# A change to a kernel

A Trainium2 kernel in raw Bass. Each change is traced through the code before it is run; then its result is given, and at the end why.

## The kernel

This version passes the check below. Parts that the changes do not touch are left out, as marked.

~~~python
import concourse.bass as bass
from concourse import mybir
from contextlib import ExitStack
F32 = mybir.dt.float32
BF16 = mybir.dt.bfloat16
F32R = mybir.dt.float32r
I32 = mybir.dt.int32
ALU = mybir.AluOpType
ACT = mybir.ActivationFunctionType
X_AXIS = mybir.AxisListType.X
P = 128
B, S, D = 8, 256, 256
NT = B * S // P
FT = D // P
# ... lines 15 to 18 left out
P_RING = 4
NH, XD = 16, 16
N_TXT, N_IMG = 1344, 257
NKEY = N_TXT + N_IMG
KT_TILES = -(-NKEY // P)
LAST = NKEY - (KT_TILES - 1) * P
MIX = N_TXT // P
HALF = N_TXT - MIX * P
# ... lines 27 to 31 left out
MAX_CHUNKS = [(0, MAXN), (MAXN, MAXN), (2 * MAXN, MAXN), (N_TXT, N_IMG)]
UNITS = 4 * 2 * len(MAX_CHUNKS)
XP_RING = 4
CHUNKS = [(0, 2), (2, 4), (4, 6), (6, 8), (8, 10), (10, 11), (11, 13)]
NCH = len(CHUNKS)
# ... lines 37 to 50 left out
CONTEXT_EVENTS = [e for j, (t0, t1) in enumerate(CHUNKS) for e in [("ct", j)] + [("kv", t) for t in range(t0, t1)]]
# ... lines 52 to 56 left out
def with_squares(events):
    return [x for e in events for x in [e] + (squares(e) if e[0] in ("q", "kv") else [])]
def attention_events(tail, prep, early):
# ... lines 60 to 62 left out
    used = set()
# ... lines 64 to 116 left out
    ev = []
    for s in range(XSTEP):
# ... lines 119 to 127 left out
        if s == 0:
            ev += [("vc", 0, KT_TILES - 2), ("vc", 0, KT_TILES - 1)]
        if prep and s - 3 * KT_TILES - 2 >= 0:
            ev.append(("vc", 1, s - 3 * KT_TILES - 2))
        ev += end[s] + late[s]
    if prep:
# ... lines 134 to 140 stand in the diff
        ev += [("kt", j), ("k2", j)]
    ev += [("k2", NCH), ("qp", 0), ("kq", 0), ("ctx",)] + [("kq", g) for g in range(1, NG)] + [("ln", 2)]
    early = with_squares(early_events())
    for u in range(UNITS):
        ev.append(("mx", NG, u))
# ... lines 146 to 150 left out
MISC = ("xT", "q", "ct", "kv", "qt", "kt", "mpost", "otr", "atr", "oproj")
TURNS = {
    "first": first_events(),
    "head": attention_events(tail=False, prep=True, early=True),
    "body": attention_events(tail=True, prep=True, early=True),
    "near": attention_events(tail=True, prep=True, early=False),
# ... lines 157 to 163 stand in the diff
        if name == turn:
            break
# ... lines 166 to 178 stand in the diff
    with ctx:
        def sb(name, shape, dt=F32, stack=ctx):
            return stack.enter_context(nc.sbuf_tensor(name, shape, dt))
        def sem(name):
            return ctx.enter_context(nc.semaphore(name))
        X = sb("X", [P, NT, D])
        ident = sb("ident", [P, P])
        identb = sb("identb", [P, P], BF16)
        stats = sb("stats", [P, NT, 6])
        meanvar = sb("meanvar", [P, NT, 2])
        rstd = sb("rstd", [P, NT])
        newton_v = sb("newton_v", [P, NT])
        newton_t = sb("newton_t", [P, NT])
        newton_i = sb("newton_i", [P, NT], I32)
# ... lines 193 to 198 stand in the diff
            wq = sb("wq", [P, FT, HQ * HD], stack=sa)
            wk = sb("wk", [P, FT, HKV * HD], stack=sa)
            wv = sb("wv", [P, FT, HKV * HD], stack=sa)
            wo = sb("wo", [P, HQ, D], stack=sa)
            QT = sb("QT", [P, NBLK, HQ, WIN], stack=sa)
            KT = sb("KT", [P, HKV, S], stack=sa)
            VT = sb("VT", [P, HKV, S], stack=sa)
            V = sb("V", [P, 3, HKV * HD], stack=sa)
            PA = sb("PA", [P, P_RING, 512], stack=sa)
            PT = sb("PT", [P, 2, 512], stack=sa)
            OT = sb("OT", [P, HQ, S], stack=sa)
            maskf = sb("maskf", [P, 3, P], stack=sa)
            mask = sb("mask", [P, 3, 4, P], BF16, stack=sa)
            rowmax = sb("rowmax", [P, P_RING, 4], stack=sa)
            negmax = sb("negmax", [P, P_RING, 4], stack=sa)
# ... lines 214 to 238 stand in the diff
            kindf = PX[0:2, :, :, :].rearrange("p a b n -> p (a b n)")[:, 0:NKEY]
            kind = kp[0:2, 0, 0, :]
            Osb = sb("Osb", [P, 2, S], stack=sbk)
            attn = sb("attn", [P, 2, D], stack=sbk)
            attnT = sb("attnT", [P, FT, S], stack=sbk)
            junk = sb("junk", [P, D], stack=sbk)
            oproj = sb("oproj", [P, 2, D], stack=sbk)
            sumsq = sb("sumsq", [P, KT_TILES + 2], stack=sbk)
            kq_rstd = sb("kq_rstd", [P, KT_TILES + 2], stack=sbk)
            xmax = sb("xmax", [P, 2, 4, 4], stack=sbk)
            m8 = sb("m8", [P, 2, 2, 4], stack=sbk)
            mneg = sb("mneg", [P, 2, 8], stack=sbk)
# ... lines 251 to 256 stand in the diff
            wr = sb("wr", [P, FT, E], stack=sc)
            tri = sb("tri", [P, E, E], stack=sc)
            w3 = sb("w3", [P, 2, 3, FT, F], stack=sc)
            w3p = sb("w3p", [P, 2, 2, 3, FT, F], F32R, stack=sc)
            logit = sb("logit", [P, NT, E], stack=sc)
            prob = sb("prob", [P, NT, E], stack=sc)
# ... lines 263 to 281 left out
        a_kv_evac = sem("a_kv_evac")
# ... lines 283 to 288 left out
        a_turned = sem("a_turned")
        a_pt = sem("a_pt")
# ... lines 291 to 304 stand in the diff
        rms_step = sem("rms_step")
        scaled = sem("scaled")
# ... lines 307 to 338 left out
        A_KV_EVAC = 9
        A_KV = 7
        CTX_DMAS = 4
        KQ = 16 * 2 * len(PARTS)
# ... lines 343 to 348 stand in the diff
                count[0] += 1
                ins.then_inc(chain, 1)
                eng.wait_ge(chain, count[0])
            return link
        def inverse_root(eng, k, src, scale, eps, n, result):
# ... lines 354 to 356 left out
            if k == 1:
                return eng.tensor_single_scalar(newton_i[:, 0:n], v.bitcast(I32), 1, ALU.logical_shift_right)
            if k == 2:
                return eng.tensor_scalar(newton_y[:, 0:n], newton_i[:, 0:n], -1.0, float(0x5F3759DF), ALU.mult, ALU.add)
            if k % 3 == 0:
                return eng.scalar_tensor_tensor(out=t, in0=y, scalar=-0.5, in1=y, op0=ALU.mult, op1=ALU.mult)
            if k % 3 == 1:
# ... lines 364 to 376 stand in the diff
            for k in range(RMS_OPS):
                link(inverse_root(eng, k, meanvar[:, :, 1], 1.0, LN_EPS, NT, rstd[:, :]))
            eng.sem_clear(chain)
        def norm_rows(eng, dst):
            for t in range(NT):
                ins = eng.tensor_scalar(dst[:, t, :], X[:, t, :], meanvar[:, t, 0:1], rstd[:, t:t + 1],
                                        ALU.subtract, ALU.mult)
                if t % 2:
                    ins.then_inc(xn_ready, 1)
        @block.sync
        def _(sp):
            for i in range(4):
                sp.dma_start(X[:, 4 * i:4 * i + 4, :],
                             x_flat[512 * i:512 * i + 512, :].rearrange("(t p) d -> p t d", p=P)).then_inc(load_x[i], 16)
            sp.dma_start(ident[:, :], a["c_ident"]).then_inc(load_const, 16)
            sp.dma_start(maskf[:, :, :], a["c_mask"]).then_inc(load_const, 16)
# ... lines 393 to 399 stand in the diff
            for i, s in enumerate(("", "_img")):
                sp.dma_start(xkv_w[i][:, :, 0:D], wt(f"wT_k{s}")).then_inc(load_b, 16)
                sp.dma_start(xkv_w[i][:, :, D:2 * D], wt(f"wT_v{s}")).then_inc(load_b, 16)
                sp.dma_start(xkv_b[i][:, 0:D], a[f"L0_xattn_k{s}_b"].partition_broadcast(P)).then_inc(load_b, 16)
                sp.dma_start(xkv_b[i][:, D:2 * D], a[f"L0_xattn_v{s}_b"].partition_broadcast(P)).then_inc(load_b, 16)
            sp.dma_start(xo_w[:, :, :], wt("wT_o")).then_inc(load_b, 16)
            sp.dma_start(xq_b[:, :], a["L0_xattn_q_b"].partition_broadcast(P)).then_inc(load_b, 16)
            sp.dma_start(xo_b[:, :], a["L0_xattn_o_b"].partition_broadcast(P)).then_inc(load_b, 16)
            for i, n in enumerate(("q", "k", "k_img")):
# ... lines 409 to 415 stand in the diff
                sp.dma_start(ctxk[:, 0:MIX, :],
                             cc[N_IMG:N_IMG + MIX * P, :].rearrange("(t p) d -> p t d", p=P)).then_inc(ctx_loaded, 16)
                sp.dma_start(ctxk[0:HALF, MIX, :], cc[N_IMG + MIX * P:NKEY, :]).then_inc(ctx_loaded, 16)
                sp.dma_start(ctxk[HALF:P, MIX, :], cc[0:P - HALF, :]).then_inc(ctx_loaded, 16)
                sp.dma_start(ctxk[:, MIX + 1, :], cc[P - HALF:2 * P - HALF, :]).then_inc(ctx_loaded, 16)
                sp.dma_start(ctxk[0:LAST, MIX + 2, :], cc[2 * P - HALF:N_IMG, :]).then_inc(ctx_loaded, 16)
# ... lines 422 to 432 stand in the diff
                    elif e[0] in ("qp", "kq"):
                        g = e[1]
                        sp.wait_ge(split_done, (NCH + 1) * c + 1 if e[0] == "qp" else (NCH + 1) * (c + 1))
                        sp.sem_inc(gone_ahead, 1)
                        if name != "first":
                            sp.wait_ge(st_made, XSTEP * b + KT_TILES * (g + 1))
# ... lines 439 to 442 left out
                        for i, (pk, pq) in enumerate(PARTS):
                            if e[0] == "kq":
                                sp.dma_start(KS[16 * i:16 * i + 16, g, :, :],
                                             kp[64 * r:64 * r + 64, pk, half, :]).then_inc(kq_loaded[g], 16)
                            if g or e[0] == "qp":
                                sp.dma_start(QS[16 * i:16 * i + 16, g, :, :],
                                             qp[64 * r:64 * r + 64, pq, half, :]).then_inc(kq_loaded[g], 16)
                    elif e[0] == "mpost":
                        g = e[1]
# ... lines 452 to 457 stand in the diff
                for h in range(4):
                    sp.dma_start(KS[KROWS:KROWS + 2, g, h, :], kind).then_inc(kind_rows, 16)
            turn("first", -1)
            turn("head", 0)
            with sp.Fori(1, B - 2) as b:
# ... lines 463 to 465 left out
            sp.wait_ge(x_added, B)
            sp.dma_start(wr[:, :, :], a["L0_ffn_Wr"].rearrange("(f p) n -> p f n", p=P)).then_inc(load_r, 16)
            sp.dma_start(tri[:, :, :], a["c_tri"]).then_inc(load_r, 16)
            def load_expert(e, i):
                for j, n in enumerate(("L0_ffn_Wg", "L0_ffn_Wu", "L0_ffn_Wd")):
                    sp.dma_start(w3[:, i, j, :, :],
                                 a[n][bass.ds(e, 1)].rearrange("o (f p) n -> p (o f) n", p=P)).then_inc(load_w[i], 16)
# ... lines 473 to 479 left out
            for g in range(TG):
                sp.wait_ge(c_down_evac, 2 + 2 * (TG * (E - 1) + g + 1))
                sp.dma_start(out_flat[512 * g:512 * g + 512, :].rearrange("(t p) d -> p t d", p=P),
                             X[:, 4 * g:4 * g + 4, :]).then_inc(stored, 16)
            sp.wait_ge(stored, 16 * TG)
        @block.tensor
        def _(pe):
# ... lines 487 to 498 left out
            pe.wait_ge(xt_ready, NT // 2)
            pe.wait_ge(load_qkv, 48)
            pe.wait_ge(const_ready, 1)
            with pe.Fori(0, B) as b:
# ... lines 503 to 507 left out
                def kv_heads(k):
                    w = wk if k < 2 else wv
                    pe.wait_ge(a_kv_evac, 1 + A_KV_EVAC * b + k)
# ... lines 511 to 518 left out
                def v_turn(t):
                    pe.wait_ge(a_kv_evac, 1 + A_KV_EVAC * b + 4 + 2 * t)
# ... lines 521 to 531 left out
                def scores(i):
                    blk, j = divmod(i, 2)
                    if i < 2:
                        pe.wait_ge(a_kv_evac, 1 + A_KV_EVAC * b + 4)
# ... lines 536 to 560 left out
                def values(i):
                    blk, j = divmod(i, 2)
                    if i == 0:
                        pe.wait_ge(a_kv_evac, 1 + A_KV_EVAC * b + 8)
# ... lines 565 to 579 left out
                pe.wait_ge(a_kv_evac, 1 + A_KV_EVAC * b + 8)
                pe.wait_ge(a_o_evac, 2 + NSTEP * (b + 1))
                for t in range(2):
                    for h in range(HQ):
# ... lines 584 to 601 stand in the diff
                        kn = key_count(t)
                        if t == 0:
# ... lines 604 to 609 left out
                    elif kind_ == "mx":
                        g, u = arg
                        h, r = divmod(u, 8)
                        qt, ch = divmod(r, 4)
                        k0, kn = MAX_CHUNKS[ch]
# ... lines 615 to 617 left out
                        pe.matmul(SM[u % 2][:, 0:kn], QS[0:KROWS, g % NG, h, qt * P:(qt + 1) * P],
                                  KS[0:KROWS, g % NG, h, k0:k0 + kn], start=True, stop=True).then_inc(smax_made, 1)
                    elif kind_ == "pv":
# ... lines 621 to 623 left out
                        kn = key_count(t)
                        pe.wait_ge(exp_done, 2 + XSTEP * bb + s + 1)
                        if g == 0:
                            pe.wait_ge(v_copied, (KT_TILES + 1) * bb + v_slots(t)[-1] + 1)
# ... lines 628 to 636 left out
                    elif kind_ == "otr":
                        bb, g = b + arg[0], arg[1]
                        pe.wait_ge(o_evac, 1 + NG * bb + g + 1)
                        for kd in range(2):
# ... lines 641 to 678 stand in the diff
                            pe.wait_ge(ctx_loaded, 80 * (b + arg[0] + 1))
                        for f in range(FT):
                            for i, t in enumerate(range(*CHUNKS[j])):
                                kn = key_count(t)
# ... lines 683 to 704 stand in the diff
                        t0, t1 = CHUNKS[j]
                        for f in range(FT):
                            for t in range(t0, t1):
# ... lines 708 to 715 stand in the diff
            turn("near", B - 2)
            turn("foot", B - 1)
            turn("last", B)
            turn_all(XN3, NT // 2)
            pe.wait_ge(xt_ready, NT)
# ... lines 721 to 761 left out
        def _(act):
# ... lines 763 to 765 left out
            def move_all(dst, count0, done):
                for i in range(NT // 2):
                    act.wait_ge(xt_made, count0 + i + 1)
                    act.activation(dst[:, :, 256 * i:256 * (i + 1)], bank[i % 2][:, :].rearrange("p (f n) -> p f n", f=FT),
                                   ACT.Copy).then_inc(done, 1)
            move_all(XT, 0, xt_ready)
            with act.Fori(0, B) as b:
                for k in range(8):
                    act.wait_ge(a_q, 8 * b + k + 1)
                    act.activation(QT[:, :, 2 * k:2 * k + 2, :].rearrange("p b h q -> p h b q"),
                                   bank[2][:, :].rearrange("p (h b q) -> p h b q", h=2, b=NBLK),
                                   ACT.Copy).then_inc(a_q_evac, 1)
                for i in range(NSTEP + 2):
                    if i < NSTEP:
                        act.wait_ge(a_negmax, NSTEP * b + i + 1)
                        act.wait_ge(a_turned, NSTEP * b + i + 1)
                        for q in range(4):
                            ins = act.activation(PA[:, i % P_RING, q * P:(q + 1) * P], pair[0][:, i % 2, q * P:(q + 1) * P],
                                                 ACT.Exp, bias=negmax[:, i % P_RING, q:q + 1], scale=1.0 / HD,
                                                 accum_out=rowsum[:, i % P_RING, q:q + 1])
                        ins.then_inc(a_exp, 1)
                    if i >= 2:
                        k = i - 2
# ... lines 789 to 808 stand in the diff
                        act.wait_ge(st_made, XSTEP * b + s + 1)
                        act.wait_ge(pv_done, XSTEP * b + s + 1)
                        act.activation(PX[0:kn, s % XP_RING, :, :], ST[s % 2][0:kn, :, :], ACT.Exp,
                                       scale=float(XD) ** -0.5).then_inc(exp_done, 1)
                    elif kind_ == "oev":
                        bb, g = b + arg[0], arg[1]
                        act.wait_ge(pv_done, XP_RING + XSTEP * bb + KT_TILES * (g + 1))
                        act.wait_ge(attn_part, NG * bb + g)
# ... lines 817 to 831 stand in the diff
                            segs = [(0, 0, S)]
                            k0, dst, part = 0, qw, qp
                            for g in range(NG):
                                act.wait_ge(kq_loaded[g], KQ * c)
                        else:
# ... lines 837 to 841 left out
                            act.wait_ge(split_done, (NCH + 1) * c + (j if j >= 2 else 0))
                            dst, part = kw[:, j % 2, :, :], kp
                        todo = [(w, s0, s1, f, o) for w, s0, s1 in segs for f in range(FT) for o in range(2)]
# ... lines 845 to 851 stand in the diff
                        if j == 0:
                            act.activation(qp[:, 1, :, :], qw[:, :, :], ACT.Copy).then_inc(k2_done, 1)
                        else:
                            k0 = CHUNKS[j - 1][0] * P
                            k1 = min(CHUNKS[j - 1][1] * P, NKEY)
                            act.activation(kp[:, 1, :, k0:k1], kw[:, (j - 1) % 2, :, 0:k1 - k0], ACT.Copy).then_inc(k2_done, 1)
                    if kind_ == "sq":
# ... lines 859 to 870 stand in the diff
                            act.activation(Vc[r0:r1, v, :, 0:XD], Vn[r0:r1, t, :].rearrange("p (h d) -> p h d", d=XD),
                                           ACT.Copy).then_inc(v_copied, 1)
            turn("first", -1)
            turn("head", 0)
            with act.Fori(1, B - 2) as b:
# ... lines 876 to 879 left out
            act.wait_ge(x_added, B)
# ... lines 881 to 883 left out
            def split(e, i):
                act.wait_ge(load_w[i], 24 * (e - i) + 48)
                act.activation(w3p[:, i, 0, :, :, :], w3[:, i, :, :, :], ACT.Copy).then_inc(w_hi, 1)
            def experts(e2, last):
                for i in range(2):
                    e = e2 + i
                    for g in range(TG):
                        n = TG * e + g
                        for m in range(FT):
                            act.wait_ge(c_gu, 2 * n + m + 1)
                            act.wait_ge(c_h, 2 * n + m + 1)
                            act.activation(silu[:, m, :], pair[m][:, 0, :], ACT.Silu).then_inc(c_silu, 1)
# ... lines 896 to 898 left out
                            act.activation(hT[:, g % 2, 0, m, :], hf[:, m, :], ACT.Copy).then_inc(c_hhi, 1)
# ... lines 900 to 904 left out
        def _(dve):
            dve.sem_inc(a_kv_evac, 1)
# ... lines 907 to 911 left out
            for m in range(4):
                ins = dve.tensor_copy(mask[:, :, m, :], maskf[:, :, :])
            ins.then_inc(const_ready, 1)
            with dve.Fori(0, B) as b:
                D2 = bank[3][:, :].rearrange("p (h n) -> p h n", h=2)
                for k in range(4):
                    dve.wait_ge(a_kv, A_KV * b + k + 1)
                    dve.tensor_copy((KT if k < 2 else VT)[:, 2 * (k % 2):2 * (k % 2) + 2, :], D2).then_inc(a_kv_evac, 1)
                for t in range(2):
                    dve.wait_ge(a_kv, A_KV * b + 5 + t)
                    dve.tensor_copy(V[:, t, :], bank[3][:, :]).then_inc(a_kv_evac, 1)
                    lo, hi = (64, 128) if t == 0 else (0, 64)
                    dve.tensor_copy(V[lo:hi, 2, :], bank[3][lo:hi, :]).then_inc(a_kv_evac, 1)
                link = dve_link(dve)
                for i in range(NSTEP + 3):
# ... lines 927 to 939 left out
                    if i >= 3:
# ... lines 941 to 943 left out
                        dve.tensor_copy(OT[:, 8 * j:8 * j + 8, blk * WIN:(blk + 1) * WIN],
                                        bank[k % 2][:, :].rearrange("p (h n) -> p h n", h=8)).then_inc(a_o_evac, 1)
# ... lines 946 to 971 stand in the diff
                        qt, ch = divmod(r, 4)
                        dve.wait_ge(smax_made, UNITS * (NG * b + g) + u + 1)
                        dve.tensor_reduce(xmax[:, qt, h, ch:ch + 1], SM[u % 2][:, 0:MAX_CHUNKS[ch][1]], X_AXIS, ALU.max)\
                           .then_inc(smax_done, 1)
                    elif kind_ == "mred":
                        g = arg[0]
                        dve.wait_ge(smax_done, 2 + UNITS * (NG * b + g + 1))
                        dve.tensor_reduce(m8[:, :, 0, :], xmax[:, :, :, 0:3], X_AXIS, ALU.max)
                        link(dve.tensor_copy(m8[:, :, 1, :], xmax[:, :, :, 3]))
# ... lines 981 to 1032 stand in the diff
                        else:
                            dve.wait_ge(rms_step, RMS_OPS * c + arg[0])
                        inverse_root(dve, arg[0], sumsq[:, :], 1.0 / D, RMS_EPS, KT_TILES + 2, kq_rstd[:, :])\
                            .then_inc(rms_step, 1)
                    elif kind_ == "sc":
                        j = arg[0]
                        dve.wait_ge(rms_step, RMS_OPS * (c + 1))
                        if j == 0:
                            for u in range(2):
                                ins = dve.tensor_scalar(qraw[:, u, :], qraw[:, u, :], kq_rstd[:, KT_TILES + u:KT_TILES + u + 1],
                                                        None, ALU.mult)
                        else:
                            for t in range(*CHUNKS[j - 1]):
                                kn = key_count(t)
                                ins = dve.tensor_scalar(ctxk[0:kn, t, :], ctxk[0:kn, t, :], kq_rstd[0:kn, t:t + 1], None,
                                                        ALU.mult)
                        ins.then_inc(scaled, 1)
# ... lines 1050 to 1059 left out
            dve.wait_ge(x_added, B)
# ... lines 1061 to 1066 left out
            link = dve_link(dve)
# ... lines 1068 to 1088 left out
            def hidden(e, g):
                n = TG * e + g
                for m in range(FT):
                    dve.wait_ge(c_silu, 2 * n + m + 1)
                    dve.wait_ge(c_hlo, 2 * n + m + 1)
                    dve.tensor_tensor(hf[:, m, :], silu[:, m, :], pair[m][:, 1, :], ALU.mult).then_inc(c_h, 1)
            def add(e, g):
                n = TG * e + g
                for u in range(2):
                    dve.wait_ge(c_down, 2 * n + u + 1)
                    for t in range(2):
                        tile = 4 * g + 2 * u + t
                        ins = dve.scalar_tensor_tensor(out=X[:, tile, :], in0=bank[u][:, t * D:(t + 1) * D],
                                                       scalar=gate[:, tile, bass.ds(e, 1)], in1=X[:, tile, :],
                                                       op0=ALU.mult, op1=ALU.add)
                    ins.then_inc(c_down_evac, 1)
# ... lines 1105 to 1111 left out
        def _(pool):
            pool.sem_inc(a_turned, P_RING)
            pool.sem_inc(a_pv, 2)
            pool.sem_inc(pv_done, XP_RING)
# ... lines 1116 to 1125 stand in the diff
                            j = arg[0]
                            k0 = CHUNKS[j][0] * P
                            k1 = min(CHUNKS[j][1] * P, NKEY)
                            kv = kw[:, j % 2, :, 0:k1 - k0]
                            pool.tensor_tensor(kv, kv, kp[:, 0, :, k0:k1], ALU.subtract).then_inc(r1_done, 1)
                    elif kind_ == "k2":
                        j = arg[0]
                        pool.wait_ge(k2_done, (NCH + 1) * c + j + 1)
                        if j == 0:
                            pool.tensor_tensor(qp[:, 2, :, :], qw[:, :, :], qp[:, 1, :, :], ALU.subtract).then_inc(split_done, 1)
                        else:
                            k0 = CHUNKS[j - 1][0] * P
                            k1 = min(CHUNKS[j - 1][1] * P, NKEY)
                            pool.tensor_tensor(kp[:, 2, :, k0:k1], kw[:, (j - 1) % 2, :, 0:k1 - k0], kp[:, 1, :, k0:k1],
                                               ALU.subtract).then_inc(split_done, 1)
# ... lines 1141 to 1147 stand in the diff
                turn("body", b)
            turn("near", B - 2)
            turn("foot", B - 1)
# ... lines 1151 to 1203 left out
~~~

## The check

Each version is built for the chip and then run in the instruction-level simulator with its race detector on. The run must end, and the outputs must be finite and agree with the reference within bounds. A version can fail by a data race, a semaphore race, a deadlock, NaN or inf, wrong values, a read of memory that it has not written, or a refusal by the build. The simulator fills memory that was never written with NaN and refuses most reads of bytes that still belong to an earlier tile.

## Change 1, to the kernel above

~~~diff
--- before.py
+++ after.py
@@ -134,7 +134,7 @@
         ev.append(("kq", 3))
     return ev
 def first_events():
-    ev = [("ctx0",), ("ln", 1)] + with_squares([("xT", 1), ("q", 1)] + [(k, 1, i) for k, i in CONTEXT_EVENTS])
+    ev = [("ln", 1)] + with_squares([("xT", 1), ("q", 1)] + [(k, 1, i) for k, i in CONTEXT_EVENTS])
     ev += [("vc", 1, t) for t in range(KT_TILES - 2)]
     ev += [("rms", k) for k in range(RMS_OPS)] + [("sc", j) for j in range(NCH + 1)] + [("qt",)]
     for j in range(NCH):
@@ -157,7 +157,18 @@
     "foot": attention_events(tail=True, prep=False, early=False),
     "last": last_events(),
 }
-MISC_COUNT = {k: sum(e[0] in MISC for e in v) for k, v in TURNS.items()}
+MISC_BANKS = 5
+FIRST_MX = next(i for i, e in enumerate(TURNS["first"]) if e[0] == "mx")
+def misc_slots(turn):
+    k = 0
+    for i, e in enumerate(TURNS[turn]):
+        if e[0] in MISC:
+            yield k % MISC_BANKS if turn == "first" and i < FIRST_MX else 0
+            k += 1
+        else:
+            yield None
+MISC_COUNT = {name: sum(m == 0 for m in misc_slots(name)) for name in TURNS}
+FIRST_COUNT = [sum(m == i for m in misc_slots("first")) for i in range(MISC_BANKS)]
 def numbered(turn, b):
     base = 0
     for name, count in (("first", 1), ("head", 1), ("body", B - 3), ("near", 1), ("foot", 1), ("last", 1)):
@@ -166,13 +177,16 @@
         base += MISC_COUNT[name] * count
     if turn == "body":
         base += (b - 1) * MISC_COUNT["body"]
-    n = 0
+    used = [0] * MISC_BANKS
     out, place = [], {}
-    for e in TURNS[turn]:
-        out.append((e, base + n))
-        if e[0] in MISC:
-            place[e] = base + n
-            n += 1
+    for e, m in zip(TURNS[turn], misc_slots(turn)):
+        if m is None:
+            out.append((e, 0, 0))
+        else:
+            n = used[m] + (base if m == 0 else 0)
+            out.append((e, m, n))
+            place[e] = (m, n)
+            used[m] += 1
     return out, place
 def decoder_layer(nc, a, out):
     ctx = ExitStack()
@@ -193,6 +207,17 @@
         newton_y = sb("newton_y", [P, NT], I32)
         pair = [ctx.enter_context(nc.psum_tensor(f"pair{i}", [P, 2, 512], F32)) for i in range(2)]
         bank = [ctx.enter_context(nc.psum_tensor(f"bank{i}", [P, 512], F32)) for i in range(4)]
+        xo_w = sb("xo_w", [P, FT, D])
+        xo_b = sb("xo_b", [P, D])
+        norm_w = sb("norm_w", [P, 3, FT])
+        ahead = ExitStack()
+        xq_b = sb("xq_b", [P, D], stack=ahead)
+        xq_w = sb("xq_w", [P, FT, D], stack=ahead)
+        xkv_b = [sb(f"xkv_b{i}", [P, 2 * D], stack=ahead) for i in range(2)]
+        xkv_w = [sb(f"xkv_w{i}", [P, FT, 2 * D], stack=ahead) for i in range(2)]
+        kv = sb("kv", [P, KT_TILES, 2 * D], stack=ahead)
+        ctxk = kv[:, :, 0:D]
+        Vn = kv[:, :, D:2 * D]
         with ExitStack() as sa:
             XT = sb("XT", [P, FT, B * S], stack=sa)
             XN = sb("XN", [P, NT, D], stack=sa)
@@ -214,25 +239,15 @@
             rowsum = sb("rowsum", [P, P_RING, 4], stack=sa)
             rowinv = sb("rowinv", [P, P_RING, 4], stack=sa)
         with ExitStack() as sbk:
-            xq_w = sb("xq_w", [P, FT, D], stack=sbk)
-            xkv_w = [sb(f"xkv_w{i}", [P, FT, 2 * D], stack=sbk) for i in range(2)]
-            xo_w = sb("xo_w", [P, FT, D], stack=sbk)
-            xq_b = sb("xq_b", [P, D], stack=sbk)
-            xkv_b = [sb(f"xkv_b{i}", [P, 2 * D], stack=sbk) for i in range(2)]
-            xo_b = sb("xo_b", [P, D], stack=sbk)
-            norm_w = sb("norm_w", [P, 3, FT], stack=sbk)
-            kv = sb("kv", [P, KT_TILES, 2 * D], stack=sbk)
-            ctxk = kv[:, :, 0:D]
-            Vn = kv[:, :, D:2 * D]
+            kp = sb("kp", [P, 3, FT, NKEY], BF16, stack=sbk)
+            kw = sb("kw", [P, 2, FT, 2 * P], stack=sbk)
+            qw = sb("qw", [P, FT, S], stack=sbk)
+            qp = sb("qp", [P, 3, FT, S], BF16, stack=sbk)
             xn = sb("xn", [P, FT, D], stack=sbk)
             xT = sb("xT", [P, FT, S], stack=sbk)
             qraw = xn
             ctxT = sb("ctxT", [P, 2, FT, 2 * P], stack=sbk)
             Vc = sb("Vc", [P, KT_TILES + 1, NH, VW], stack=sbk)
-            kw = sb("kw", [P, 2, FT, 2 * P], stack=sbk)
-            kp = sb("kp", [P, 3, FT, NKEY], BF16, stack=sbk)
-            qw = sb("qw", [P, FT, S], stack=sbk)
-            qp = sb("qp", [P, 3, FT, S], BF16, stack=sbk)
             KS = sb("KS", [P, NG, 4, NKEY], BF16, stack=sbk)
             QS = sb("QS", [P, NG, 4, S], BF16, stack=sbk)
             PX = sb("PX", [P, XP_RING, 2, 512], stack=sbk)
@@ -251,6 +266,7 @@
             mT = sb("mT", [8, S], BF16, stack=sbk)
             oinv = sb("oinv", [P, 2, 2, 4], stack=sbk)
             otmp = sb("otmp", [P, 2, 2, 64], stack=sbk)
+        ahead.close()
         with ExitStack() as sc:
             XT3 = sb("XT3", [P, 2, FT, B * S], F32R, stack=sc)
             XN3 = sb("XN3", [P, NT, D], stack=sc)
@@ -291,14 +307,16 @@
         a_pv = sem("a_pv")
         a_o_evac = sem("a_o_evac")
         load_b = sem("load_b")
+        load_kind = sem("load_kind")
+        v_init = sem("v_init")
         zero_rows = sem("zero_rows")
         kind_ready = sem("kind_ready")
         kind_rows = sem("kind_rows")
         b_init = sem("b_init")
         ctx_loaded = sem("ctx_loaded")
         gone_ahead = sem("gone_ahead")
-        misc_full = sem("misc_full")
-        misc_free = sem("misc_free")
+        misc_full = [sem(f"misc_full{i}") for i in range(MISC_BANKS)]
+        misc_free = [sem(f"misc_free{i}") for i in range(MISC_BANKS)]
         b_xn = sem("b_xn")
         v_copied = sem("v_copied")
         sq_done = sem("sq_done")
@@ -343,6 +361,8 @@
         x_flat = a["x"].rearrange("b s d -> (b s) d")
         out_flat = out.rearrange("b s d -> (b s) d")
         block = ctx.enter_context(nc.Block())
+        def misc_banks(pair, bank):
+            return [bank[3][:, :]] + [pair[i][:, j, :] for i in range(2) for j in range(2)]
         def dve_link(eng):
             count = [0]
             def link(ins):
@@ -364,13 +384,14 @@
                 return eng.tensor_tensor(t, t, v, ALU.mult)
             return eng.scalar_tensor_tensor(out=result if k == RMS_OPS - 1 else y, in0=t, scalar=1.5, in1=y,
                                             op0=ALU.add, op1=ALU.mult)
-        def norm_stats(eng, loads=False):
+        def norm_stats(eng, loads=False, stats_made=False):
             link = dve_link(eng)
-            for t in range(NT):
+            for t in range(0 if stats_made else NT):
                 if loads and t % 4 == 0:
                     eng.wait_ge(load_x[t // 4], 16)
                 ins = eng.bn_stats(stats[:, t, :], X[:, t, :])
-            link(ins)
+            if not stats_made:
+                link(ins)
             for t in range(NT):
                 ins = eng.bn_aggr(meanvar[:, t, :], stats[:, t, :])
             link(ins)
@@ -393,7 +414,6 @@
             for w, n in ((wk, "L0_attn_Wk"), (wq, "L0_attn_Wq"), (wv, "L0_attn_Wv")):
                 sp.dma_start(w[:, :, :], a[n].rearrange("(f p) n -> p f n", p=P)).then_inc(load_qkv, 16)
             sp.dma_start(wo[:, :, :], a["L0_attn_Wo"].rearrange("(h p) n -> p h n", p=P)).then_inc(load_o, 16)
-            sp.wait_ge(a_kv_evac, 1 + A_KV_EVAC * B)
             def wt(name):
                 return a[name].rearrange("(f p) n -> p f n", p=P)
             sp.dma_start(xq_w[:, :, :], wt("wT_q")).then_inc(load_b, 16)
@@ -409,7 +429,6 @@
                 for f in range(FT):
                     sp.dma_start(norm_w[:, i, f:f + 1],
                                  a[f"L0_xattn_norm_{n}_w"][f * P:(f + 1) * P].unsqueeze(1)).then_inc(load_b, 16)
-            sp.dma_start(kindf, a["c_kind"]).then_inc(load_b, 16)
             c_ = a["ctx_2048"]
             def load_ctx(c):
                 cc = c_[bass.ds(c, 1)].rearrange("o k d -> (o k) d")
@@ -422,11 +441,10 @@
             def turn(name, b):
                 c = b + 1
                 events, place = numbered(name, b)
-                for e, n in events:
-                    if e[0] == "ctx0":
-                        load_ctx(0)
-                    elif e[0] == "ctx":
-                        sp.wait_ge(misc_full, place[("kt", NCH - 1)] + 1)
+                for e, m, n in events:
+                    if e[0] == "ctx":
+                        m, n = place[("kt", NCH - 1)]
+                        sp.wait_ge(misc_full[m], n + 1)
                         sp.sem_inc(gone_ahead, 1)
                         if name != "near":
                             load_ctx(c + 1)
@@ -452,6 +470,9 @@
                         sp.wait_ge(mT_ready, NG * b + g + 1)
                         sp.sem_inc(gone_ahead, 1)
                         sp.dma_start(QS[KROWS:KROWS + 2, g % NG, :, :], mT[:, :]).then_inc(m_rows, 16)
+            load_ctx(0)
+            sp.wait_ge(a_kv_evac, 1 + A_KV_EVAC * B)
+            sp.dma_start(kindf, a["c_kind"]).then_inc(load_kind, 16)
             sp.wait_ge(kind_ready, 1)
             sp.wait_ge(zero_rows, 1)
             for g in range(NG):
@@ -584,18 +605,19 @@
                         mm = pe.matmul(bank[3][:, t * D:(t + 1) * D], OT[:, h, t * P:(t + 1) * P], wo[:, h, :],
                                        start=(h == 0), stop=(h == HQ - 1))
                 mm.then_inc(a_kv, 1)
-            ST, SM, OB, MB = pair, (bank[0], bank[1]), bank[2], bank[3]
+            ST, SM, OB = pair, (bank[0], bank[1]), bank[2]
+            misc = misc_banks(pair, bank)
             OBv = OB[:, :].rearrange("p (k q) -> p k q", k=2)
-            pe.wait_ge(load_b, 16 * 19)
-            pe.wait_ge(b_init, 3)
-            pe.wait_ge(kind_rows, 16 * NH)
+            pe.wait_ge(load_b, 16 * 18)
+            pe.wait_ge(b_init, 2)
             def turn(name, b):
                 c = b + 1
                 events, place = numbered(name, b)
-                for e, n in events:
+                for e, m, n in events:
                     kind_, arg = e[0], e[1:]
+                    MB = misc[m]
                     if kind_ in MISC and not (name == "first" and n == 0):
-                        pe.wait_ge(misc_free, n)
+                        pe.wait_ge(misc_free[m], n)
                     if kind_ == "st":
                         s = arg[0]
                         g, t = divmod(s, KT_TILES)
@@ -641,38 +663,41 @@
                             for qt in range(2):
                                 o = (2 * kd + qt) * P
                                 mm = pe.transpose(MB[:, o:o + P], Osb[:, kd, qt * P:(qt + 1) * P], ident[:, :])
-                        mm.then_inc(misc_full, 1)
+                        mm.then_inc(misc_full[m], 1)
                     elif kind_ == "atr":
                         pe.wait_ge(attn_part, NG * b)
                         for f in range(FT):
                             for qt in range(2):
                                 o = f * S + qt * P
                                 mm = pe.transpose(MB[:, o:o + P], attn[:, qt, f * P:(f + 1) * P], ident[:, :])
-                        mm.then_inc(misc_full, 1)
+                        mm.then_inc(misc_full[m], 1)
                     elif kind_ == "oproj":
                         for qt in range(2):
                             for f in range(FT):
                                 mm = pe.matmul(MB[:, qt * D:(qt + 1) * D], attnT[:, f, qt * P:(qt + 1) * P], xo_w[:, f, :],
                                                start=(f == 0), stop=(f == FT - 1))
-                        mm.then_inc(misc_full, 1)
+                        mm.then_inc(misc_full[m], 1)
                     elif kind_ == "mpost":
                         pe.wait_ge(mneg_ready, NG * b + arg[0] + 1)
                         for qt in range(2):
                             mm = pe.transpose(MB[0:8, qt * P:(qt + 1) * P], mneg[:, qt, :], ident[:, :])
-                        mm.then_inc(misc_full, 1)
+                        mm.then_inc(misc_full[m], 1)
                     elif kind_ == "xT":
                         pe.wait_ge(b_xn, b + arg[0] + 1)
                         for f in range(FT):
                             for u in range(2):
                                 o = f * S + u * P
                                 mm = pe.transpose(MB[:, o:o + P], xn[:, u, f * P:(f + 1) * P], ident[:, :])
-                        mm.then_inc(misc_full, 1)
+                        mm.then_inc(misc_full[m], 1)
                     elif kind_ == "q":
+                        if name == "first":
+                            mx, n_xt = place[("xT", arg[0])]
+                            pe.wait_ge(misc_free[mx], n_xt + 1)
                         for u in range(2):
                             for f in range(FT):
                                 mm = pe.matmul(MB[:, u * D:(u + 1) * D], xT[:, f, u * P:(u + 1) * P], xq_w[:, f, :],
                                                start=(f == 0), stop=(f == FT - 1))
-                        mm.then_inc(misc_full, 1)
+                        mm.then_inc(misc_full[m], 1)
                     elif kind_ == "ct":
                         j = arg[1]
                         if j == 0:
@@ -683,22 +708,25 @@
                                 o = f * 2 * P + i * P
                                 mm = pe.transpose(MB[:, o:o + kn], ctxk[0:kn, t, f * P:(f + 1) * P],
                                                   ident[0:kn, 0:kn])
-                        mm.then_inc(misc_full, 1)
+                        mm.then_inc(misc_full[m], 1)
                     elif kind_ == "kv":
                         t = arg[1]
                         j, i0 = chunk_of(t)
+                        if name == "first":
+                            mc, n_ct = place[("ct", arg[0], j)]
+                            pe.wait_ge(misc_free[mc], n_ct + 1)
                         for i, r0, r1 in kinds_of(t):
                             for f in range(FT):
                                 mm = pe.matmul(MB[r0:r1, :], ctxT[:, j % 2, f, i0 * P + r0:i0 * P + r1], xkv_w[i][:, f, :],
                                                start=(f == 0), stop=(f == FT - 1))
-                        mm.then_inc(misc_full, 1)
+                        mm.then_inc(misc_full[m], 1)
                     elif kind_ == "qt":
                         pe.wait_ge(scaled, (NCH + 1) * c + 1)
                         for f in range(FT):
                             for u in range(2):
                                 o = f * S + u * P
                                 mm = pe.transpose(MB[:, o:o + P], qraw[:, u, f * P:(f + 1) * P], ident[:, :])
-                        mm.then_inc(misc_full, 1)
+                        mm.then_inc(misc_full[m], 1)
                     elif kind_ == "kt":
                         j = arg[0]
                         pe.wait_ge(scaled, (NCH + 1) * c + j + 2)
@@ -708,8 +736,11 @@
                                 kn = key_count(t)
                                 o = f * 256 + (t - t0) * P
                                 mm = pe.transpose(MB[:, o:o + kn], ctxk[0:kn, t, f * P:(f + 1) * P], ident[0:kn, 0:kn])
-                        mm.then_inc(misc_full, 1)
+                        mm.then_inc(misc_full[m], 1)
             turn("first", -1)
+            for i in range(1, MISC_BANKS):
+                pe.wait_ge(misc_free[i], FIRST_COUNT[i])
+            pe.wait_ge(kind_rows, 16 * NH)
             turn("head", 0)
             with pe.Fori(1, B - 2) as b:
                 turn("body", b)
@@ -789,20 +820,22 @@
                         act.wait_ge(a_turned, P_RING + NSTEP * b + k + 1)
                         act.wait_ge(a_pv, NSTEP * b + k + 1)
                         act.activation(PT[:, k % 2, :], pair[1][:, k % 2, :], ACT.Copy).then_inc(a_pt, 1)
-            ST, OB, MB = pair, bank[2], bank[3]
-            MB3 = MB[:, :].rearrange("p (f n) -> p f n", f=FT)
+            ST, OB = pair, bank[2]
+            misc = misc_banks(pair, bank)
             act.sem_inc(exp_done, 2)
             act.sem_inc(o_evac, 1)
             act.wait_ge(a_kv_evac, 1 + A_KV_EVAC * B)
-            act.wait_ge(b_init, 3)
-            act.wait_ge(load_b, 16 * 19)
+            act.wait_ge(b_init, 2)
+            act.wait_ge(load_b, 16 * 18)
+            act.wait_ge(load_kind, 16)
             act.activation(kind, kindf, ACT.Copy).then_inc(kind_ready, 1)
             def turn(name, b):
                 c = b + 1
                 events, place = numbered(name, b)
                 rows_made = {("sq",) + q[1:]: place[e] for e in place if e[0] in ("q", "kv") for q in squares(e)}
-                for e, n in events:
+                for e, m, n in events:
                     kind_, arg = e[0], e[1:]
+                    MB3 = misc[m].rearrange("p (f n) -> p f n", f=FT)
                     if kind_ == "st":
                         s = arg[0]
                         kn = key_count(s % KT_TILES)
@@ -817,15 +850,15 @@
                         act.activation(Osb[:, :, :], OB[:, :].rearrange("p (k q) -> p k q", k=2), ACT.Copy)\
                            .then_inc(o_evac, 1)
                     elif kind_ in ("xT", "atr"):
-                        act.wait_ge(misc_full, n + 1)
-                        act.activation((xT if kind_ == "xT" else attnT)[:, :, :], MB3, ACT.Copy).then_inc(misc_free, 1)
+                        act.wait_ge(misc_full[m], n + 1)
+                        act.activation((xT if kind_ == "xT" else attnT)[:, :, :], MB3, ACT.Copy).then_inc(misc_free[m], 1)
                     elif kind_ == "ct":
                         j = arg[1]
                         kn = min(CHUNKS[j][1] * P, NKEY) - CHUNKS[j][0] * P
-                        act.wait_ge(misc_full, n + 1)
-                        act.activation(ctxT[:, j % 2, :, 0:kn], MB3[:, :, 0:kn], ACT.Copy).then_inc(misc_free, 1)
+                        act.wait_ge(misc_full[m], n + 1)
+                        act.activation(ctxT[:, j % 2, :, 0:kn], MB3[:, :, 0:kn], ACT.Copy).then_inc(misc_free[m], 1)
                     elif kind_ in ("qt", "kt"):
-                        act.wait_ge(misc_full, n + 1)
+                        act.wait_ge(misc_full[m], n + 1)
                         if kind_ == "qt":
                             if name != "first":
                                 act.wait_ge(split_done, (NCH + 1) * c)
@@ -845,7 +878,7 @@
                         for w, s0, s1, f, o in todo:
                             to = dst[:, f, s0 - k0:s1 - k0] if o == 0 else part[:, 0, f, s0:s1]
                             ins = act.activation(to, MB3[:, f, s0 - k0:s1 - k0], ACT.Copy, scale=norm_w[:, w, f:f + 1])
-                        ins.then_inc(misc_free, 1)
+                        ins.then_inc(misc_free[m], 1)
                     elif kind_ == "k2":
                         j = arg[0]
                         act.wait_ge(r1_done, (NCH + 1) * c + j + 1)
@@ -859,12 +892,15 @@
                         t = arg[1]
                         kn = P if t >= KT_TILES else key_count(t)
                         src = qraw[:, t - KT_TILES, :] if t >= KT_TILES else ctxk[0:kn, t, :]
-                        act.wait_ge(misc_free, rows_made[e] + 1)
+                        m, n = rows_made[e]
+                        act.wait_ge(misc_free[m], n + 1)
                         act.wait_ge(sq_done, (KT_TILES + 2) * (b + arg[0]) + (t - KT_TILES if t >= KT_TILES else t + 2))
                         act.activation(junk[0:kn, :], src, ACT.Square, accum_out=sumsq[0:kn, t:t + 1])\
                            .then_inc(sq_done, 1)
                     elif kind_ == "vc":
                         cb, t = b + arg[0], arg[1]
+                        if name == "first" and t == 0:
+                            act.wait_ge(v_init, 3)
                         if not (name in ("first", "head") and cb in (0,)):
                             act.wait_ge(pv_done, XP_RING + XSTEP * (cb - 1) + (NG - 1) * KT_TILES + t + 1)
                         for v, (i, r0, r1) in zip(v_slots(t), kinds_of(t)):
@@ -946,26 +982,28 @@
                 dve.wait_ge(a_kv, A_KV * (b + 1))
                 xv = X[:, bass.ds(2 * b, 2), :]
                 dve.tensor_tensor(xv, xv, D2, ALU.add).then_inc(a_kv_evac, 1)
+                dve.wait_ge(a_kv_evac, 1 + A_KV_EVAC * (b + 1))
+                for u in range(2):
+                    t = bass.ds(2 * b + u, 1)
+                    ins = dve.bn_stats(stats[:, t, :].rearrange("p o s -> p (o s)"), X[:, t, :].rearrange("p o d -> p (o d)"))
+                link(ins)
                 dve.sem_clear(chain)
-            SM, OB, MB = (bank[0], bank[1]), bank[2], bank[3]
-            MB2 = MB[:, :].rearrange("p (u n) -> p u n", u=2)
+            SM, OB = (bank[0], bank[1]), bank[2]
+            misc = misc_banks(pair, bank)
             dve.sem_inc(smax_done, 2)
             dve.wait_ge(a_kv_evac, 1 + A_KV_EVAC * B)
-            norm_stats(dve)
-            dve.memset(Vc[:, :, :, :], 1.0).then_inc(b_init, 1)
-            dve.wait_ge(b_init, 1)
-            dve.memset(Vc[HALF:P, MIX, :, :], 0.0)
-            dve.memset(Vc[0:HALF, MIX + 1, :, :], 0.0)
+            norm_stats(dve, stats_made=True)
             dve.memset(sumsq[:, :], 1.0).then_inc(b_init, 1)
             dve.memset(OB[:, :], 0.0).then_inc(b_init, 1)
-            dve.wait_ge(b_init, 3)
-            dve.wait_ge(load_b, 16 * 19)
+            dve.wait_ge(b_init, 2)
+            dve.wait_ge(load_b, 16 * 18)
             def turn(name, b):
                 c = b + 1
                 events, place = numbered(name, b)
                 link = dve_link(dve)
-                for e, n in events:
+                for e, m, n in events:
                     kind_, arg = e[0], e[1:]
+                    MB, MB2 = misc[m], misc[m].rearrange("p (u n) -> p u n", u=2)
                     if kind_ == "mx":
                         g, u = arg
                         h, r = divmod(u, 8)
@@ -981,52 +1019,53 @@
                         dve.tensor_scalar(mneg[:, :, :], m8[:, :, :, :].rearrange("p a k h -> p a (k h)"), -1.0, None,
                                           ALU.mult).then_inc(mneg_ready, 1)
                     elif kind_ == "mpost":
-                        dve.wait_ge(misc_full, n + 1)
+                        dve.wait_ge(misc_full[m], n + 1)
                         dve.wait_ge(m_rows, 16 * (NG * b + arg[0]))
-                        dve.tensor_copy(mT[:, :], MB[0:8, 0:S]).then_inc(misc_free, 1)
-                        dve.wait_ge(misc_free, n + 1)
+                        dve.tensor_copy(mT[:, :], MB[0:8, 0:S]).then_inc(misc_free[m], 1)
+                        dve.wait_ge(misc_free[m], n + 1)
                         dve.sem_inc(mT_ready, 1)
                     elif kind_ == "otr":
                         bb, g = b + arg[0], arg[1]
-                        dve.wait_ge(misc_full, n + 1)
+                        dve.wait_ge(misc_full[m], n + 1)
                         ov = MB[:, :].rearrange("p (k q h d) -> p k q h d", k=2, q=2, h=4)
                         link(dve.reciprocal(oinv[:, :, :, :], ov[:, :, :, :, XD]))
                         for kd in range(2):
                             ins = dve.tensor_tensor(otmp[:, kd, :, :].rearrange("p q (h d) -> p q h d", h=4),
                                                     ov[:, kd, :, :, 0:XD],
                                                     oinv[:, kd, :, :].unsqueeze(3).to_broadcast([P, 2, 4, XD]), ALU.mult)
-                        ins.then_inc(misc_free, 1)
-                        dve.wait_ge(misc_free, n + 1)
+                        ins.then_inc(misc_free[m], 1)
+                        dve.wait_ge(misc_free[m], n + 1)
                         dve.tensor_tensor(attn[:, :, 64 * g:64 * g + 64], otmp[:, 0, :, :], otmp[:, 1, :, :], ALU.add)\
                            .then_inc(attn_part, 1)
                     elif kind_ == "oproj":
-                        dve.wait_ge(misc_full, n + 1)
+                        dve.wait_ge(misc_full[m], n + 1)
                         dve.tensor_tensor(oproj[:, :, :], MB2, xo_b[:, :].unsqueeze(1).to_broadcast([P, 2, D]), ALU.add)\
-                           .then_inc(misc_free, 1)
-                        dve.wait_ge(misc_free, n + 1)
+                           .then_inc(misc_free[m], 1)
+                        dve.wait_ge(misc_free[m], n + 1)
                         xv = X[:, bass.ds(2 * (b - 1), 2), :]
                         dve.tensor_tensor(xv, xv, oproj[:, :, :], ALU.add).then_inc(x_added, 1)
                     elif kind_ == "ln":
                         c2 = b + arg[0]
                         if arg[0] == 2:
-                            dve.wait_ge(misc_full, place[("qt",)] + 1)
+                            m, n = place[("qt",)]
+                            dve.wait_ge(misc_full[m], n + 1)
                         for u in range(2):
                             ins = dve.tensor_scalar(xn[:, u, :], X[:, bass.ds(2 * c2 + u, 1), :].rearrange("p o d -> p (o d)"),
                                                     meanvar[:, bass.ds(2 * c2 + u, 1), 0:1].rearrange("p o d -> p (o d)"),
                                                     rstd[:, bass.ds(2 * c2 + u, 1)], ALU.subtract, ALU.mult)
                         ins.then_inc(b_xn, 1)
                     elif kind_ == "q":
-                        dve.wait_ge(misc_full, n + 1)
+                        dve.wait_ge(misc_full[m], n + 1)
                         dve.tensor_tensor(qraw[:, :, :], MB2, xq_b[:, :].unsqueeze(1).to_broadcast([P, 2, D]), ALU.add)\
-                           .then_inc(misc_free, 1)
+                           .then_inc(misc_free[m], 1)
                     elif kind_ == "kv":
                         t = arg[1]
-                        dve.wait_ge(misc_full, n + 1)
+                        dve.wait_ge(misc_full[m], n + 1)
                         if not (name == "first" and arg[0] == 1):
                             dve.wait_ge(v_copied, (KT_TILES + 1) * (b + arg[0] - 1) + v_slots(t)[-1] + 1)
                         for i, r0, r1 in kinds_of(t):
                             ins = dve.tensor_tensor(kv[r0:r1, t, :], MB[r0:r1, :], xkv_b[i][r0:r1, :], ALU.add)
-                        ins.then_inc(misc_free, 1)
+                        ins.then_inc(misc_free[m], 1)
                     elif kind_ == "rms":
                         if arg[0] == 0:
                             dve.wait_ge(sq_done, (KT_TILES + 2) * (c + 1))
@@ -1116,10 +1155,10 @@
             def turn(name, b):
                 c = b + 1
                 events, place = numbered(name, b)
-                for e, n in events:
+                for e, m, n in events:
                     kind_, arg = e[0], e[1:]
                     if kind_ in ("qt", "kt"):
-                        pool.wait_ge(misc_free, n + 1)
+                        pool.wait_ge(misc_free[m], n + 1)
                         if kind_ == "qt":
                             pool.tensor_tensor(qw[:, :, :], qw[:, :, :], qp[:, 0, :, :], ALU.subtract).then_inc(r1_done, 1)
                         else:
@@ -1141,7 +1180,12 @@
             pool.wait_ge(a_kv_evac, 1 + A_KV_EVAC * B)
             pool.memset(KS[96:P, :, :, :], 0.0)
             pool.memset(QS[96:P, :, :, :], 0.0).then_inc(zero_rows, 1)
-            pool.wait_ge(b_init, 3)
+            pool.wait_ge(zero_rows, 1)
+            pool.memset(Vc[:, :, :, :], 1.0).then_inc(v_init, 1)
+            pool.wait_ge(v_init, 1)
+            pool.memset(Vc[HALF:P, MIX, :, :], 0.0).then_inc(v_init, 1)
+            pool.wait_ge(v_init, 2)
+            pool.memset(Vc[0:HALF, MIX + 1, :, :], 0.0).then_inc(v_init, 1)
             turn("first", -1)
             turn("head", 0)
             with pool.Fori(1, B - 2) as b:
~~~

### Trace

1. The diff, in order.
- `first_events` drops `ctx0`. `misc_slots` spreads the misc events of "first" before the first `mx` over five PSUM banks, and `numbered` returns (event, bank, n).
- `xo_w`, `xo_b`, `norm_w` move to the outer stack; `xq_*`, `xkv_*`, `kv` move to `ahead`, live during `sa`; `kp`, `kw`, `qw`, `qp` come first in `sbk`.
- New `load_kind`, `v_init`, and lists `misc_full`, `misc_free`.
- `norm_stats(stats_made)`; DVE's attention loop makes `bn_stats`.
- SP: weight loads and `load_ctx(0)` go before the wait on `a_kv_evac`; `kindf` signals `load_kind`.
- PE: waits `load_b` 16*18 and `b_init` 2; the wait on `kind_rows` moves from before `turn("first", -1)` to before `turn("head", 0)`; new waits in `q` and `kv`.
- ACT: indexed semaphores, `load_kind`, `v_init` 3. DVE: Vc memsets removed. Pool: Vc memsets added.

2. Space. `ahead` plus the three outer tensors: 2048+1024+24+1024+2048+4096+8192+26624 = 45080 bytes. `sa`, with HQ 16, HD 128 and HKV 4 as the slices suggest: six tensors of 16384, four of 4096, V 6144, PA 8192, PT 4096, masks 4608, about 137.7 KB. With X and the small outer tensors the sum is near 201 KB, against about 208 KiB usable by the Trainium skill's SBUF page. During `sbk` the same names are live as before; `sc` grows by 3096 bytes. The stacks close in LIFO order. No refusal is visible.

3. Does an early load hit a live buffer? `kv`, `xkv_w` and the rest now sit below `sa`, so `load_ctx(0)` overlaps nothing in attention. `("ct",1,0)` at b = -1 waits `ctx_loaded` 80*(−1+1+1) = 80, five DMAs. `load_b`: 1 + 8 + 3 + 6 = 18 DMAs, so 16*18 is the full count. The overlaid region holds `sa`; ACT, DVE, Pool and SP's `kindf` all wait `a_kv_evac` at 1+9*B, and PE reaches "first" through `b_init` 2, posted by DVE after that wait. Closed.

4. Statistics in the loop. DVE increments `a_kv_evac` 4 + 4 + 1 = 9 times per trip, so `dve.wait_ge(a_kv_evac, 1 + A_KV_EVAC * (b + 1))` passes only after the X add finishes. The last `bn_stats` is linked on `chain` before `dve.sem_clear(chain)`. `norm_stats` skips its first link and then goes to `bn_aggr`, so `ins` is always defined. Closed.

5. Five banks. In "first", misc events 0,1,2,3,4,5 take m = 0,1,2,3,4,0, with n = 0 for the first five and 1 for the sixth. PE waits `misc_free[0]` at 1 for that sixth event, so each bank has one event open at a time, and the increments from ACT and DVE on one semaphore stay serial. Banks 1 to 4 are halves of `pair`, which ST uses; before "head", `pe.wait_ge(misc_free[i], FIRST_COUNT[i])` drains each. After the first `mx`, m is 0 only, so `MISC_COUNT["first"]`, the count of m == 0, is the right base for "head".

6. Does pipelining over banks lose a data order? `q` needs xT from ACT: PE waits `misc_free[mx]` at n_xt+1. `kv` needs ctxT: PE waits the `ct` event's bank. The ctxT ring: ACT writes `ctxT[:, j % 2]` only after `misc_full` of ct j, which follows the kv matmuls of j-2; the Trainium skill's TensorE page states that matmuls complete in program order. `sq` waits `misc_free[m]` of its row's own event. `qt` and `kt` wait `scaled`. These hold.

7. Vc. Pool's three memsets post `v_init` 1, 2, 3, each waited by the next. ACT's first `vc` (t = 0) in "first" waits 3, and later `vc` events follow it on the same queue. PE reads Vc after `v_copied`. The moved writer is ordered before its readers.

8. `kind`. It is `kp[0:2, 0, 0, :]`, the hi part of key half 0, partitions 0 and 1. ACT writes it (`act.activation(kind, kindf, ACT.Copy).then_inc(kind_ready, 1)`). SP waits `kind_ready` and `zero_rows`, then issues 16 DMAs `KS[KROWS:KROWS + 2, g, h, :] <- kind`, each adding 16 to `kind_rows`. Who next writes those bytes? ACT, in the `kt` events of "first": `part = kp`, `to = part[:, 0, f, s0:s1]` with f = 0, all partitions, columns 0 to 255 for j = 0 and onward. Which line orders that write after the DMA reads?

9. Before the change it was PE: `pe.wait_ge(kind_rows, 16 * NH)` stood before `turn("first", -1)`, so every transpose in it, and each `misc_full` that ACT's `kt` waits on, came after the DMAs completed. Now PE waits `kind_rows` only after the whole of "first". Candidates for another chain:
- ACT's `kt` waits `misc_full[m]`, from PE, which now carries `load_b`, `b_init`, `scaled`, `ctx_loaded`; none comes after the 16 DMAs.
- `split_done` comes from Pool, which waits `misc_free` and `k2_done`, not `kind_rows`.
- `kq_loaded[g]` at KQ*c with c = 0 is satisfied at zero.
- `v_init` 3 is Pool's and comes from its own memsets, behind `a_kv_evac` at 1 + `A_KV_EVAC` * B but not `kind_rows`.
- SP's place in program order does not help: the Trainium skill's DMA page says the ordering an author has is the completion semaphore.

Lines 837 to 841 of the `kt` branch are left out; the old kernel needed no `kind_rows` wait there, and the diff adds none.

10. Timing. ACT's `kt` comes long after `kind` is made, behind `ct`, `kv`, `sq`, `vc`, `rms` and `sc`, so the DMAs would normally have read already and the values would come out right. The accesses are still unordered: a DMA read of `kp[0:2, 0, 0, :]` and an ACT write of the same bytes. KS itself is safe, since its kind rows, rows 96 and 97, are first read in "head", behind PE's wait on `kind_rows`; "first" holds `mx` events, but these read `KS[0:KROWS]` and exclude the kind rows, so no second fault arises.

11. Weighing. Space, counts, bank slots, `v_init` and statistics close with printed lines. The open point is `kind` in `kp`: PE's `kind_rows` wait, which guarded it, is now placed after the `kt` writes of "first". A race detector that goes by semaphores would meet this on every schedule. The forecast is a data race between the kind-row DMAs and ACT's first `kt` evacuation.

Verdict before the run: it fails with a data race (chance of passing: 14 in 100).

### Result

The version failed with a data race.

~~~text
RaceCondition: Single-core race (core 0)
WRITE(kp) without proper synchronization with prior op READ(kp) that updates kind_rows to 256, but this WRITE only waited on kind_rows >= 0. The prior op is SDMA packets on HWDGE queue of SP (qSPDynamicHW) engines 0,1 (#49 on engine 0).
Prior Instruction I-104 :  SP DMACopy out=[dt.bfloat16@KS_set+2893007:[[25616, 2], [1, 1601]]] in=[dt.bfloat16@kp_set:[[9606, 2], [1, 1601]]] queue=qSPDynamicHW mode=Copy oob_is_err=True cce_op=AluOpType.bypass single_packet=False ant_dge_precooked=False  update:S[kind_rows]+=16
Current Instruction I-6386 : ACT Activation out=[dt.bfloat16@kp_set:[[9606, 128], [1, 256]]] in=[dt.float32@pair1_set:[[1024, 128], [1, 256]], 0, dt.float32@norm_w_set+2:[[6, 128], [1, 1]], 0] func=ActivationFunctionType.Copy 
~~~

## Trying a fix

Steps 8 and 9 found this fault: I-104, one of SP's 16 reads of `kind`, takes `kind_rows` to 256, while I-6386 is ACT's 256-column `kt` write from `pair1`, with 0 of that count waited. ACT must wait for 256 before its first `kt` write.

~~~diff
--- before.py
+++ after.py
@@ -860,4 +860,6 @@
                     elif kind_ in ("qt", "kt"):
                         act.wait_ge(misc_full[m], n + 1)
+                        if name == "first" and e == ("kt", 0):
+                            act.wait_ge(kind_rows, 16 * NH)
                         if kind_ == "qt":
                             if name != "first":
~~~

All 16 copies add 16 each, so 256 means every read of `kind` has landed; later `kt` writes follow on ACT's queue. SP needs only `load_kind`'s copy, `kind_ready` and `zero_rows`, all given before ACT reaches this wait, so no cycle arises. PE keeps its own wait before "head", and no space or count changes. The remaining risk is a second fault later in the run, in the bank rotation or a left-out line. Chance of passing: 84 in 100.

The patched version passed the check.

The pass bears out the cause and shows no second fault; the patched version was not run on a chip. The patch cures the fault: it orders ACT's first `kt` write after all sixteen copies. It gives up only ACT's freedom to start that write earlier, and PE still enters "first" without the wait. The forecast's "SP needs only" is false: before the `kindf` load SP also waits `a_kv_evac` at 1 + `A_KV_EVAC * B`, which closes no cycle.

## Why change 1 failed

The deciding rule is in the code and the message, and the Trainium skill's DMA page adds that the completion semaphore is the ordering an author has: a compute engine that next writes the source bytes of an SP DMA must be behind it, or behind that of a later SP DMA on the same SDMA engines. Before the change, PE's wait ahead of `turn("first", -1)` reached ACT through `misc_full`. A chip has the same hazard: a late DMA would copy projected keys into the kind rows. The gap in time makes that improbable.

The trace in hindsight. The forecast was right, and by the true cause: step 8 asked what orders ACT's write after the DMA reads, and step 9 found that the moved wait no longer does.

Step 10 is false in "rows 96 and 97". I-104 writes at `KS_set+2893007`, and 2893007 = 112*25616 + 15*1601, so the kind rows are 112 and 113; 96 is only where the zero memset starts. The step's `mx` reads of `KS[0:KROWS]` do exclude them.

Steps 2 and 9 rest partly on unprinted lines: the head sizes, and the left-out lines of the `kt` branch. The message settles the latter: nothing there waits on `kind_rows`.

To carry over. When a change moves an engine's wait on a DMA's completion semaphore later, list every buffer the DMA reads as well as the one it fills, and check that the next write of each source byte by any compute engine is still ordered after that DMA's completion, most directly by a wait on that semaphore, its own or one that reaches it through other semaphores.
